# A change to a kernel

A Trainium2 kernel in raw Bass. Each change is traced through the code before it is run; then its result is given, and at the end why.

## The inputs

From the reference program:

~~~python
kernel_name = 'mk_conv_attn_hybrid_d2_conv_nchw256_r2_79b051'
~~~

The reference program's inputs, by name, type and shape:

~~~text
x: float32 [16, 128, 32, 32]
L0_conv_dw0_w: float32 [128, 1, 3, 3]
L0_conv_dw0_bn: float32 [4, 128]
L0_conv_ffn0_w1: float32 [256, 128]
L0_conv_ffn0_bn1: float32 [4, 256]
L0_conv_ffn0_w2: float32 [128, 256]
L0_conv_ffn0_bn2: float32 [4, 128]
L0_conv_qkv_w: float32 [4, 64, 32]
L0_conv_qkv_bn: float32 [4, 4, 64]
L0_conv_qdw_w: float32 [64, 1, 5, 5]
L0_conv_qdw_bn: float32 [4, 64]
L0_conv_attn_bias: float32 [4, 49]
L0_conv_proj_w: float32 [128, 128]
L0_conv_proj_bn: float32 [4, 128]
L0_conv_dw1_w: float32 [128, 1, 3, 3]
L0_conv_dw1_bn: float32 [4, 128]
L0_conv_ffn1_w1: float32 [256, 128]
L0_conv_ffn1_bn1: float32 [4, 256]
L0_conv_ffn1_w2: float32 [128, 256]
L0_conv_ffn1_bn2: float32 [4, 128]
L1_attn_ln_gamma: float32 [128]
L1_attn_ln_beta: float32 [128]
L1_attn_Wq: float32 [128, 128]
L1_attn_bq: float32 [128]
L1_attn_Wk: float32 [128, 128]
L1_attn_bk: float32 [128]
L1_attn_Wv: float32 [128, 128]
L1_attn_bv: float32 [128]
L1_attn_Wpos: float32 [128, 128]
L1_attn_u_bias: float32 [4, 32]
L1_attn_v_bias: float32 [4, 32]
L1_attn_Wout: float32 [128, 128]
L1_attn_bout: float32 [128]
L1_ffn_Wg: float32 [128, 8]
L1_ffn_bg: float32 [8]
L1_ffn_W1: float32 [8, 128, 512]
L1_ffn_b1: float32 [8, 512]
L1_ffn_W2: float32 [8, 512, 128]
L1_ffn_b2: float32 [8, 128]
~~~

## The kernel

This version passes the check below. Parts that the changes do not touch are left out, as marked.

~~~python
from contextlib import ExitStack
import numpy as np
import concourse.bass as bass
from concourse import mybir
F32 = mybir.dt.float32
F32R = mybir.dt.float32r
ALU = mybir.AluOpType
ACT = mybir.ActivationFunctionType
AX = mybir.AxisListType
C = 128
T = 1024
P = 128
TT = T // P
HALF = 512
# ... lines 15 to 17 left out
class Chain:
    def __init__(self, sem, per):
        self.sem, self.per = sem, per
    def begin(self, eng, n):
        self.eng, self.base, self.k = eng, n * self.per, 0
    def step(self, instruction):
        instruction.then_inc(self.sem, 1)
        self.k += 1
        self.eng.wait_ge(self.sem, self.base + self.k)
    def end(self):
        assert self.k == self.per, (self.k, self.per)
# ... lines 29 to 36 left out
def moe_phase(nc, NB, x_dram, out_dram, wg, bg, w1, b1, w2, b2, ident_dram, lower_dram):
# ... lines 38 to 43 left out
    with ExitStack() as ctx:
        def sb(name, shape, dt=F32):
            return ctx.enter_context(nc.sbuf_tensor("moe_" + name, shape, dt))
        def sem(name):
            return ctx.enter_context(nc.semaphore("moe_" + name))
        def psum(name, shape):
            return ctx.enter_context(nc.psum_tensor("moe_" + name, shape, F32))
        ident = sb("ident", [P, P])
# ... lines 52 to 105 left out
        norm_chain = Chain(sem("norm_step"), 3)
        gate_chain = Chain(sem("gate_step"), 9)
# ... lines 108 to 130 left out
        def _(sp):
            sp.dma_start(ident[:], ident_dram).then_inc(weights_loaded, 16)
# ... lines 133 to 190 left out
        def _(act):
# ... lines 192 to 211 left out
            def weigh(n, k, first):
                act.wait_ge(diff_ready, n + 1)
                act.activation(flat(gate[:]), flat(diff[:]), ACT.Exp).then_inc(exp_ready, 1)
# ... lines 215 to 217 left out
        def _(dve):
# ... lines 219 to 235 left out
            def variance(n, k, first):
# ... lines 237 to 239 left out
                dve.tensor_scalar(var[:], total[:], 1.0 / C, 1e-5, ALU.mult, ALU.add).then_inc(var_ready, 1)
            def normalise(n, k, first):
                dve.wait_ge(rstd_ready, n + 1)
                dve.wait_ge(centred, n + 1)
                dve.tensor_tensor(xc[:], xc[:], col_bcast(rstd[:], C), ALU.mult).then_inc(normed, 1)
# ... lines 245 to 279 left out
            def residual(n, k):
                dve.wait_ge(gate_spread[0], 16 * n + 16)
                for half in range(2):
                    part = slice(half * HALF, (half + 1) * HALF)
                    dve.wait_ge(out_done, GROUPS * n + half + 1)
                    dve.tensor_tensor(acc[k][:, part], out_ps[:, half, :], x[k][:, part], ALU.add).then_inc(out_used, 1)
            def add_group(n, k, q):
                e, half = divmod(q, 2)
                part = slice(half * HALF, (half + 1) * HALF)
# ... lines 289 to 295 left out
                dve.tensor_tensor(scaled[:], out_ps[:, half, :], gate_all[:, e, part], ALU.mult).then_inc(out_used, 1)
                dve.wait_ge(out_used, GROUPS * n + 2 + q + 1)
                dve.tensor_tensor(acc[k][:, part], acc[k][:, part], scaled[:], ALU.add).then_inc(summed, 1)
# ... lines 299 to 309 left out
        def _(pe):
            def turn_x(n, k, first):
# ... lines 312 to 314 left out
                for t in range(TT):
                    last = pe.transpose(turn[:, t * P:(t + 1) * P], x[k][:, t * P:(t + 1) * P], ident[:])
                last.then_inc(x_turned, 1)
            def turn_norm(n, k, first):
                pe.wait_ge(normed, n + 1)
                for t in range(TT):
                    last = pe.transpose(turn[:, t * P:(t + 1) * P], xc[:, t, :], ident[:])
                last.then_inc(norm_turned, 1)
            def logits(n, k, first):
# ... lines 324 to 327 left out
                for t in range(TT):
                    cols = slice(t * P, (t + 1) * P)
# ... lines 330 to 332 left out
            def turn_gates(n, k, first):
                pe.wait_ge(gates_ready, n + 1)
                for t in range(TT):
                    last = pe.transpose(turn[0:E, t * P:(t + 1) * P], logit[:, t, :], ident[:])
                last.then_inc(gates_turned, 1)
            def run(n, k, ahead):
                def biases():
                    pe.wait_ge(gateT_ready, n + 1)
                    for half in range(2):
                        part = slice(half * HALF, (half + 1) * HALF)
                        if not (isinstance(n, int) and n == 0):
                            pe.wait_ge(out_used, GROUPS * n + half - 1)
                        pe.matmul(out_ps[:, half, :], b2s[:], gateT[k][:, part], start=True, stop=True).then_inc(out_done, 1)
                def first_product(g):
                    e, half, m = g // (2 * MC), g // MC % 2, g % MC
                    part = slice(half * HALF, (half + 1) * HALF)
                    rows = slice(m * P, (m + 1) * P)
                    pe.wait_ge(gelu_done, CHUNKS * n + max(g - NH + 1, 0))
                    for j, (w, a) in enumerate(((w1h, xnh[k]), (w1l, xnh[k]), (w1h, xnl[k]))):
                        last = pe.matmul(hid_ps[:, g % NH, :], w[:, e, rows], a[:, part], start=(j == 0), stop=(j == 2))
# ... lines 353 to 376 left out
HEADS = 4
DH = C // HEADS
# ... lines 379 to 385 left out
def attention_phase(nc, NB, x_dram, y_dram, gamma, beta, w_qkv, bq, bk, bv, u_bias, v_bias, pos_stack, pos_t,
                    w_out, b_out, ident_dram, rot_dram, keys_dram, masks_dram, heads_dram):
    SCALE = 1.0 / float(np.sqrt(C))
    with ExitStack() as ctx:
        def sb(name, shape, dt=F32):
            return ctx.enter_context(nc.sbuf_tensor("att_" + name, shape, dt))
        def sem(name):
            return ctx.enter_context(nc.semaphore("att_" + name))
        def psum(name, shape):
            return ctx.enter_context(nc.psum_tensor("att_" + name, shape, F32))
        ident = sb("ident", [P, P])
# ... lines 397 to 452 left out
        norm_chain = Chain(sem("norm_step"), 3)
        turned_back = sem("turned_back")
        rot_chain = Chain(sem("rot_step"), 3)
        context_chain = Chain(sem("context_step"), 4)
        block = ctx.enter_context(nc.Block())
        before = {0: ["R0"], 1: ["R1"], 2: ["M1"], 3: ["M2"], 4: ["M3"], 5: ["M4"], 6: ["M6"], 7: ["X"]}
        after = {1: ["M0"], 5: ["M5"], 6: ["M7"]}
        image_items = {(0, 1): "V", (0, 3): "TX", (1, 0): "O", (1, 3): "TN", (2, 0): "Q", (2, 2): "K"}
        first_items = ["TX", "TN", "Q", "K", "R0", "R1"] + [f"M{i}" for i in range(TT)] + ["X"]
# ... lines 462 to 468 left out
        OF_NEXT_IMAGE = ("TX", "TN", "Q", "K")
        FIRST = len(first_items)
        def is_first(n):
            return isinstance(n, int) and n == 0
        def is_last(n):
            return isinstance(n, int) and n == NB - 1
        def number_of(n, name, h=None):
            ahead = order[:order.index((name, h))]
            if is_first(n):
# ... lines 478 to 481 left out
        def prepared_number(n, name):
            return first_items.index(name) if is_first(n) else number_of(n - 1, name)
        left_out = len(OF_NEXT_IMAGE) + 2 + TT + 1
        LAST_O = FIRST - 1 + len(order) * NB - left_out
        def image_loop(eng, prologue, step):
            for number, item in enumerate(first_items):
                prologue(item, number)
            def image(n):
                number = number_of(n, *order[0])
                for h in range(HEADS):
                    for i in range(STEPS):
                        placed = []
                        for names in (before[i], after.get(i, []) + ([image_items[h, i]] if (h, i) in image_items else [])):
                            numbered = []
                            for name in names:
# ... lines 497 to 499 left out
                                if is_first(n) and name == "O":
# ... lines 501 to 512 left out
        def _(sp):
            sp.dma_start(ident[:], ident_dram).then_inc(loaded, 16)
# ... lines 515 to 526 left out
            def load_stack(h):
                rows = slice(h * DH, (h + 1) * DH)
                for j, (a, b) in enumerate(((qh, kh), (ql, kh), (qh, kl))):
                    to = slice(j * DH, (j + 1) * DH)
                    sp.dma_start(raw(qs[to, h, :]), raw(a[rows, :])).then_inc(stack_loaded[h], 16)
                    sp.dma_start(raw(ks[to, h, :]), raw(b[rows, :])).then_inc(stack_loaded[h], 16)
# ... lines 533 to 537 left out
            def image(n):
# ... lines 539 to 541 left out
                if not is_first(n):
# ... lines 543 to 563 left out
        def _(pool):
# ... lines 565 to 583 left out
            def step(n, h, i, before, after):
# ... lines 585 to 588 left out
                pool.tensor_tensor(w[:, a:b], w[:, a:b], w[:, T:T + b - a], ALU.add).then_inc(band_step, 1)
                pool.wait_ge(band_step, J + 1)
                pool.tensor_tensor(w[:, a:b], w[:, a:b], w[:, T + b - a:T + 2 * (b - a)], ALU.add).then_inc(band_done, 1)
                if not (is_first(n) and h == 0 and i == 0):
# ... lines 593 to 598 left out
        def _(act):
# ... lines 600 to 602 left out
            def consume(item, number, image, head):
                if item in ("V", "TN", "Q", "K"):
# ... lines 605 to 609 left out
                elif item == "Q":
                    act.activation(qk[:], scratch[:, 0:T], ACT.Identity, bias=bias_q[:]).then_inc(scratch_read, 1)
                elif item == "K":
# ... lines 613 to 627 left out
            def take_sums(hh):
                act.wait_ge(sums_done, STEPS * hh + STEPS)
                if not is_first(hh):
# ... lines 631 to 633 left out
            def step(n, h, i, before, after):
                J = HEADS * STEPS * n + STEPS * h + i
                act.wait_ge(scores_done, J + 1)
                if not is_first(n) or STEPS * h + i >= 2:
# ... lines 638 to 640 left out
                act.activation(weights[i % 2][:, 0:width], score_ps[:, 0:width], ACT.Exp, scale=SCALE).then_inc(exps_done, 1)
                if not (is_first(n) and h == 0 and i == 0):
                    high_of(J - 1, i - 1, early=is_first(n) and h == 0 and i < 3)
                for item in before:
                    consume(*item)
                if i == 1 and not (is_first(n) and h == 0):
# ... lines 647 to 655 left out
        def _(dve):
            dve.wait_ge(loaded, 17 * 16)
            dve.tensor_copy(identr[:], ident[:])
# ... lines 659 to 665 left out
            low_rows = slice(2 * DH, 3 * DH)
# ... lines 667 to 675 left out
            dve.tensor_scalar(v_less_u[:], head_of[:], vec[:, 6:7], None, ALU.mult).then_inc(split_step, 1)
            dve.tensor_scalar(mask_u[:], head_of[:], vec[:, 5:6], None, ALU.mult).then_inc(split_step, 1)
            dve.wait_ge(split_step, 8)
            dve.tensor_tensor(v_less_u[:], v_less_u[:], mask_u[:], ALU.subtract).then_inc(setup_step, 1)
            dve.tensor_tensor(bias_q[:], vec[:, 2:3], vec[:, 5:6], ALU.add).then_inc(setup_step, 1)
            dve.wait_ge(setup_ps, 1)
            dve.tensor_copy(flat(pos_bias[:]), scratch[:, 0:2 * HEADS])
            dve.tensor_tensor(bias_out[:], scratch[:, 2 * HEADS:2 * HEADS + 1], vec[:, 7:8], ALU.add).then_inc(setup_step, 1)
            dve.wait_ge(setup_step, 5)
            def rotate(half, number, image, head):
                part = slice(half * HALF, (half + 1) * HALF)
                rot_chain.begin(dve, 2 * (HEADS * image + head) + half)
                dve.wait_ge(scratch_filled, number + 1)
                dve.scalar_tensor_tensor(turned[:, 0, :], scratch[:, 0:HALF], pos_bias[:, 0, head:head + 1], cos_t[:, part], ALU.add, ALU.mult)
                ins = dve.scalar_tensor_tensor(turned[:, 1, :], scratch[:, HALF:2 * HALF], pos_bias[:, 1, head:head + 1], sin_t[:, part], ALU.add, ALU.mult)
                ins.then_inc(scratch_read, 1)
                dve.wait_ge(scratch_read, number + 1)
                rot_chain.step(dve.tensor_tensor(rotated_f[:], turned[:, 0, :], turned[:, 1, :], ALU.add))
                rot_chain.step(dve.tensor_copy(rot_h[head % 2][:, part], rotated_f[:]))
                rot_chain.step(dve.tensor_tensor(rot_l[head % 2][:, part], rotated_f[:], raw(rot_h[head % 2][:, part]), ALU.subtract))
                rot_chain.end()
            def consume(item, number, image, head):
# ... lines 698 to 704 left out
                elif item == "TX":
                    norm_chain.begin(dve, image)
                    dve.wait_ge(scratch_filled, number + 1)
                    norm_chain.step(dve.tensor_reduce(total[:], scratch_tiles, AX.X, ALU.add))
                    norm_chain.step(dve.tensor_scalar(mean[:], total[:], 1.0 / C, None, ALU.mult))
# ... lines 710 to 716 left out
                elif item == "O":
                    dve.wait_ge(scratch_filled, number + 1)
                    dve.wait_ge(y_loaded, 16 * image + 16)
                    dve.scalar_tensor_tensor(y[:], scratch[:, 0:T], bias_out[:], y[:], ALU.add, ALU.add).then_inc(scratch_read, 1)
            def variance(n):
                dve.wait_ge(squared, n + 1)
                norm_chain.step(dve.tensor_reduce(total[:], sq[:], AX.X, ALU.add))
                norm_chain.end()
                dve.tensor_scalar(var[:], total[:], (1.0 + 1e-5) / C, 1e-10, ALU.mult, ALU.add).then_inc(var_ready, 1)
            def normalise(n):
                dve.wait_ge(rstd_ready, n + 1)
                dve.tensor_tensor(xc[:], xc[:], col_bcast(rstd[:], C), ALU.mult).then_inc(normed, 1)
# ... lines 729 to 733 left out
            def split_q(n):
                dve.wait_ge(scratch_read, prepared_number(n, "Q") + 1)
                if not is_first(n):
# ... lines 737 to 740 left out
            def split_k(n):
                dve.wait_ge(scratch_read, prepared_number(n, "K") + 1)
# ... lines 743 to 745 left out
            def divide_sums(hh, h, stage):
                low = slice(DH, 2 * DH)
                if stage == 0:
                    context_chain.begin(dve, hh)
# ... lines 750 to 755 left out
                elif stage == 2:
                    context_chain.step(dve.tensor_tensor(sums_rest[:], sums_rest[:], sums[0:DH, :], ALU.add))
                    context_chain.end()
                else:
                    dve.wait_ge(turned_back, hh + 1)
                    dve.tensor_tensor(context[h * DH:(h + 1) * DH, :], sums_rest[:], recip_all[:], ALU.mult).then_inc(context_ready, 1)
            def prologue(item, number):
# ... lines 763 to 768 left out
                elif item == "Q":
                    split_q(0)
                elif item == "K":
                    split_k(0)
            later = {(0, 5): variance, (0, 7): normalise, (1, 4): split_z, (2, 1): split_q, (2, 3): split_k}
            def step(n, h, i, before, after):
# ... lines 775 to 778 left out
                if 2 <= i < 6 and not (is_first(n) and h == 0):
# ... lines 780 to 787 left out
        def _(pe):
# ... lines 789 to 804 left out
            def by_bank(a, b):
                while a < b:
                    end = min(b, (a // HALF + 1) * HALF)
                    yield a, end
                    a = end
            def scores(h, i):
                keys = slice(i * P, (i + 1) * P)
# ... lines 812 to 816 left out
                stacked = ks[:, h, keys]
# ... lines 818 to 820 left out
                for kt, r in ((keys_h, rh), (keys_h, rl), (keys_l, rh)):
                    for c, d in by_bank(a, T):
                        products.append((c, d, kt[:, 0, keys], r[:, c:d]))
                    for c, d in by_bank(0, a):
                        products.append((c, d, kt[:, 1, keys], r[:, c + 1:d + 1]))
                    products.append((nxt, nxt + b - a, kt[:, 1, keys], r[:, a + 1:b + 1]))
# ... lines 827 to 830 left out
            def maxima(h, i):
                tile = slice(i * P, (i + 1) * P)
                after_tile = slice(i * P + 1, (i + 1) * P + 1)
# ... lines 834 to 848 left out
            def fill(item, number, image, head):
                pe.wait_ge(scratch_read, number)
                if item == "TX":
                    pe.wait_ge(x_loaded, 16 * image + 16)
                    for t in range(TT):
                        last = pe.transpose(scratch[:, t * P:(t + 1) * P], x[:, t * P:(t + 1) * P], ident[:])
                elif item == "TN":
                    pe.wait_ge(normed, image + 1)
                    for t in range(TT):
                        last = pe.transpose(scratch[:, t * P:(t + 1) * P], xc[:, t, :], ident[:])
                elif item in ("Q", "K"):
                    pe.wait_ge(z_low, image + 1)
                    w = 0 if item == "Q" else 1
# ... lines 862 to 866 left out
                elif item[0] == "R":
                    part = slice(int(item[1]) * HALF, (int(item[1]) + 1) * HALF)
                    pe.wait_ge(stack_loaded[head], 96 * (image + 1))
                    last = total_up(scratch, [(s * HALF, (s + 1) * HALF, posw[:, head, s, :], qs[0:3 * DH, head, part])
# ... lines 871 to 877 left out
                elif item == "X":
                    for t in range(TT):
                        last = pe.transpose(scratch[0:1, t * P:(t + 1) * P], neg_max[:, t:t + 1], ident[:])
# ... lines 881 to 885 left out
            def sum_values(n, h, i):
                J = HEADS * STEPS * n + STEPS * h + i
                pe.wait_ge(weights_ready, J + 1)
                if i == 0:
                    if h == 0:
                        pe.wait_ge(scratch_read, number_of(n, "V") + 1)
                    if not (is_first(n) and h == 0):
                        pe.wait_ge(sums_read, HEADS * n + h)
                both = vals[:, i, h, :, :].rearrange("p a d -> p (a d)")
                for part in (weights_h[i % 2], weights_l[i % 2]):
                    for c in (0, HALF):
                        last = pe.matmul(sum_ps[0:3 * DH, c:c + HALF], both, part[:, c:c + HALF],
                                         start=(i == 0 and part is weights_h[i % 2]), stop=(i == STEPS - 1 and part is weights_l[i % 2]))
                last.then_inc(sums_done, 1)
            def step(n, h, i, before, after):
                J = HEADS * STEPS * n + STEPS * h + i
                if not (is_first(n) and h == 0 and i == 0):
# ... lines 903 to 915 left out
                elif not is_first(n):
                    sum_values(n - 1, HEADS - 1, STEPS - 2 + i)
                for item in after:
                    fill(*item)
            image_loop(pe, lambda item, number: fill(item, number, 0, 0), step)
            for i in (STEPS - 2, STEPS - 1):
                sum_values(NB - 1, HEADS - 1, i)
            fill("O", LAST_O, NB - 1, 0)
SIDE = 32
WS = 7
NW = 5
WIN = WS * WS
WINDOWS = NW * NW
# ... lines 929 to 934 stand in the diff
AT_WINDOW_SCALE = 0.25
def conv_phase(nc, NB, x_dram, y_dram, bn_dram, taps_dram, qtaps_dram, ffn_in_dram, ffn_out_dram, qk_dram, v_dram,
               proj_dram, bias_dram, group_dram, ident_dram):
    with ExitStack() as ctx:
        def sb(name, shape, dt=F32):
            return ctx.enter_context(nc.sbuf_tensor("conv_" + name, shape, dt))
        def sem(name):
            return ctx.enter_context(nc.semaphore("conv_" + name))
        ident, group = sb("ident", [P, P]), sb("group", [P, P])
        bnp = sb("bnp", [P, 4, len(BN)])
        scale, shift, root = (sb(s, [P, len(BN)]) for s in ("scale", "shift", "root"))
        minus_half = sb("minus_half", [P, len(BN)])
        taps, qtaps = sb("taps", [P, 2, 9]), sb("qtaps", [P, 25])
        w_in, w_out = sb("w_in", [P, 2, 2 * C]), sb("w_out", [P, 2, 2, C])
        w_qk, w_v, w_proj = sb("w_qk", [P, 4, C]), sb("w_v", [P, 2, 64]), sb("w_proj", [P, C])
        bias = sb("bias", [P, HEADS * WIN])
        x, xo = sb("x", [P, T]), sb("xo", [P, T])
        stats, squares, parts = sb("stats", [P, 2, 6]), sb("squares", [P, 4]), sb("parts", [P, 2])
        gm, gsq, gshift = (sb(s, [P, 2]) for s in ("gm", "gsq", "gshift"))
        gvar, grstd = sb("gvar", [P, 1]), sb("grstd", [P, 1])
        xp = sb("xp", [P, SIDE + 2, SIDE + 2])
        x1 = sb("x1", [P, T])
        hidden = sb("hidden", [P, 2, T])
        branch = sb("branch", [P, T])
# ... lines 959 to 964 stand in the diff
        score = sb("score", [P, SLOTS, HEADS * WIN])
        most, total, recip = (sb(s, [P, SLOTS * HEADS]) for s in ("most", "total", "recip"))
        prob = sb("prob", [P, SLOTS, HEADS, 64])
        probT = sb("probT", [P, 2 * SLOTS, P])
        mixed = sb("mixed", [P, WINDOWS * WIN])
        projected = sb("projected", [P, WINDOWS, WIN])
        x3 = sb("x3", [P, SIDE + 2, SIDE + 2])
        x4 = sb("x4", [P, T])
        branch4 = sb("branch4", [P, T])
        y = sb("y", [P, T])
        zero = [xp[:], x2[:], x3[:], qp[:], q[:, SLOTS * QROW:], keys[0][:], keys[1][:], values[:], prob[:], gshift[:, 1:2]]
        ZEROED, LOADED = len(zero), 11 * 16
        NT = 4
        tile = [ctx.enter_context(nc.psum_tensor(f"conv_tile{r}", [P, 2 * HALF], F32)) for r in range(NT)]
        loaded, const_set, zeroed, root_ready, fold_step, folded = (
            sem(s) for s in ("loaded", "const_set", "zeroed", "root_ready", "fold_step", "folded"))
        tile_filled = [sem(f"tile{r}_filled") for r in range(NT)]
# ... lines 982 to 1000 stand in the diff
        assert len(main_items) % NT == 0 and FIRST % NT == 0
        def is_first(n):
            return isinstance(n, int) and n == 0
        def is_last(n):
            return isinstance(n, int) and n == NB - 1
        def items_of(n):
            return [m for m in main_items if not (is_first(n) and m in F1) and not (is_last(n) and m in NEXT)]
        def place(n, item):
            if n is None:
                at, whole = first_items.index(item), 0
            else:
                skipped = 0 if is_first(n) else len(F1)
                at, whole = FIRST - skipped + items_of(n).index(item), len(main_items) // NT * n
            return at % NT, whole + at // NT
        LAST_F1 = FIRST - len(F1) + len(main_items) * (NB - 1) + len(items_of(NB - 1))
# ... lines 1016 to 1026 left out
        def bank_cols(j):
            return j // 10 * HALF + j % 10 * WIN
# ... lines 1029 to 1034 left out
        def _(sp):
            for to, of in ((ident[:], ident_dram), (group[:], group_dram), (bnp[:], bn_dram), (taps[:], taps_dram),
                           (qtaps[:], qtaps_dram), (w_in[:], ffn_in_dram), (w_out[:], ffn_out_dram), (w_qk[:], qk_dram),
                           (w_v[:], v_dram), (w_proj[:], proj_dram), (bias[:], bias_dram)):
                sp.dma_start(to, of).then_inc(loaded, 16)
# ... lines 1040 to 1043 left out
            def turn(n):
# ... lines 1045 to 1047 left out
                if not is_first(n):
# ... lines 1049 to 1052 left out
        def used(eng, where):
            eng.wait_ge(tile_used[where[0]], where[1] + 1)
        def filled(eng, where):
            eng.wait_ge(tile_filled[where[0]], where[1] + 1)
        def prepared(n, item):
            return place(None, item) if is_first(n) else place(n - 1, item)
        def last_ffn(n, item):
            return last_place(item) if is_last(n) else place(n + 1, item)
        @block.gpsimd
        def _(pool):
# ... lines 1063 to 1069 left out
            def add_branch(n):
                used(pool, prepared(n, "F0c"))
                if not is_first(n):
                    pool.wait_ge(x3_ready, n)
                pool.tensor_tensor(x2[:, 0:SIDE, 0:SIDE], image(branch), image(x1), ALU.add).then_inc(x2_ready, 1)
            def add_last(n):
                used(pool, last_ffn(n, "F1c"))
                if not is_first(n):
                    pool.wait_ge(stored, 16 * n)
                pool.tensor_tensor(y[:], branch4[:], x4[:], ALU.add).then_inc(y_step, 1)
                pool.wait_ge(y_step, n + 1)
                pool.wait_ge(xo_loaded, 16 * n + 16)
                pool.tensor_tensor(y[:], y[:], xo[:], ALU.add).then_inc(y_ready, 1)
# ... lines 1083 to 1086 left out
            def turn(n):
                if not is_first(n):
# ... lines 1089 to 1094 left out
        def _(act):
# ... lines 1096 to 1098 left out
            def batch_norm(where, out, source, name, func=ACT.Identity, rows=slice(0, P), last=True):
                ins = act.activation(out, source, func, bias=col(shift, name)[rows, :], scale=col(scale, name)[rows, :])
                if last:
                    ins.then_inc(tile_used[where[0]], 1)
            def ffn(where, number, out):
                for j, item in enumerate("abc"):
                    at = where(f"F{number}{item}")
                    filled(act, at)
# ... lines 1107 to 1110 left out
            def ffn0(n):
                if not is_first(n):
                    act.wait_ge(x2_ready, n)
                ffn(lambda item: prepared(n, item), 0, branch)
            def ffn1(n):
                if not is_first(n):
                    act.wait_ge(y_step, n)
                ffn(lambda item: last_ffn(n, item), 1, branch4)
            def turn(n):
                act.wait_ge(x2_ready, n + 1)
                for row in range(NW):
                    cut = x2[:, row * WS:(row + 1) * WS, :].rearrange("p r (w c) -> p w r c", w=NW)
                    ins = act.activation(xw[:, row * NW:(row + 1) * NW, :].rearrange("p w (r c) -> p w r c", r=WS), cut, ACT.Copy)
# ... lines 1124 to 1131 stand in the diff
                    batch_norm(at, inside[:, s:s + k, 0:WS, :], source, "q", last=(s > 0))
                for g in range(2):
                    at = place(n, f"K{g}")
                    filled(act, at)
                    for h in range(HEADS):
                        rows = slice(h * DH, (h + 1) * DH)
                        for s, k in ((0, 10), (10, SLOTS - 10)):
# ... lines 1139 to 1144 stand in the diff
                    first, k = 16 * v, min(16, WINDOWS - 16 * v)
                    for low in range(2):
                        rows = slice(64 * low, 64 * low + WIN)
                        source = tile[at[0]][rows, 0:k * 64].rearrange("p (w a d) -> p w a d", w=k, a=2)
                        ins = act.activation(values[rows, first:first + k, :, low * DH:(low + 1) * DH], source, ACT.Copy)
# ... lines 1150 to 1157 stand in the diff
                    filled(act, at)
                    act.activation(flat(probT[:, 8 * j:8 * j + k, :]), tile[at[0]][:, 0:k * P], ACT.Copy).then_inc(tile_used[at[0]], 1)
                for name, out, bn, func in (("A", mixed, "value", ACT.Relu), ("P", projected, "proj", ACT.Identity)):
                    for j, (first, k) in enumerate(((0, 20), (20, WINDOWS - 20))):
                        at = place(n, f"{name}{j}")
                        filled(act, at)
                        banks = [(w, min(10, k - w)) for w in range(0, k, 10)]
                        for w, kk in banks:
                            to = out[:, first + w:first + w + kk, :] if name == "P" else out[:, (first + w) * WIN:(first + w + kk) * WIN]
                            source = tile[at[0]][:, bank_cols(w):bank_cols(w) + kk * WIN]
                            if name == "P":
                                to = flat(to)
                            batch_norm(at, to, source, bn, func, last=(w == banks[-1][0]))
# ... lines 1171 to 1174 left out
        def _(dve):
# ... lines 1176 to 1178 left out
            dve.tensor_scalar(root[:], bnp[:, 3, :], EPS, None, ALU.add).then_inc(fold_step, 1)
            dve.wait_ge(root_ready, 1)
            dve.tensor_tensor(scale[:], bnp[:, 0, :], root[:], ALU.mult).then_inc(fold_step, 1)
            dve.wait_ge(fold_step, 2)
            dve.tensor_tensor(shift[:], bnp[:, 2, :], scale[:], ALU.mult).then_inc(fold_step, 1)
            dve.wait_ge(fold_step, 3)
            dve.tensor_tensor(shift[:], bnp[:, 1, :], shift[:], ALU.subtract).then_inc(fold_step, 1)
            for j, name in enumerate(("dw0", "dw1")):
                dve.tensor_scalar(taps[:, j, :], taps[:, j, :], col(scale, name), None, ALU.mult).then_inc(fold_step, 1)
            dve.wait_ge(fold_step, 6)
            dve.tensor_scalar(taps[:, :, 4:5], taps[:, :, 4:5], 1.0, None, ALU.add).then_inc(fold_step, 1)
# ... lines 1190 to 1199 stand in the diff
                    if j == 0:
# ... lines 1201 to 1207 stand in the diff
                chain.end()
            def moments_of(n):
                moment_chain.begin(dve, n)
                dve.wait_ge(x_loaded, 16 * n + 16)
                for c in range(2):
                    ins = dve.bn_stats(stats[:, c, :], x[:, c * HALF:(c + 1) * HALF])
                moment_chain.step(ins)
                quarters = flat(stats[:]).rearrange("p (q k) -> p q k", k=3)
                means, deviations = quarters[:, :, 1], quarters[:, :, 2]
                moment_chain.step(dve.tensor_tensor(squares[:], means, means, ALU.mult))
                moment_chain.step(dve.scalar_tensor_tensor(squares[:], deviations, 4.0 / T, squares[:], ALU.mult, ALU.add))
                moment_chain.end()
                dve.tensor_reduce(parts[:, 0:1], means, AX.X, ALU.add)
                dve.tensor_reduce(parts[:, 1:2], squares[:], AX.X, ALU.add).then_inc(moments_ready, 1)
            def group_norm(n):
                group_chain.begin(dve, n)
                at = prepared(n, "G")
                filled(dve, at)
                dve.tensor_copy(gm[:], tile[at[0]][:, 0:2]).then_inc(tile_used[at[0]], 1)
                used(dve, at)
                group_chain.step(dve.tensor_tensor(gsq[:, 0:1], gm[:, 0:1], gm[:, 0:1], ALU.mult))
                group_chain.step(dve.tensor_tensor(gsq[:, 1:2], gm[:, 1:2], gsq[:, 0:1], ALU.subtract))
                dve.tensor_scalar(gvar[:], gsq[:, 1:2], EPS, None, ALU.add).then_inc(gvar_ready, 1)
                dve.wait_ge(grstd_ready, n + 1)
                group_chain.step(dve.scalar_tensor_tensor(gshift[:, 0:1], gm[:, 0:1], -1.0, grstd[:], ALU.mult, ALU.mult))
                group_chain.end()
                dve.tensor_scalar(xp[:, 1:SIDE + 1, 1:SIDE + 1], image(x), grstd[:], gshift[:, 0:1], ALU.mult, ALU.add).then_inc(xp_ready, 1)
                dve.wait_ge(xp_ready, n + 1)
                if not is_first(n):
                    dve.wait_ge(x2_ready, n)
                convolve(conv0_chain, n, image(x1), xp, taps[:, 0, :], 3, SIDE, SIDE, "dw0", x1_ready)
# ... lines 1239 to 1245 stand in the diff
                    filled(dve, at)
                    k = min(4, SLOTS - 4 * j)
                    for s in range(0, k, 2):
                        kk = min(2, k - s)
                        source = tile[at[0]][:, s // 2 * HALF:s // 2 * HALF + kk * HEADS * WIN].rearrange("p (s m) -> p s m", s=kk)
                        ins = dve.scalar_tensor_tensor(score[:, 4 * j + s:4 * j + s + kk, :], source, AT_WINDOW_SCALE,
                                                       bias[:].unsqueeze(1).to_broadcast([P, kk, HEADS * WIN]), ALU.mult, ALU.add)
                    ins.then_inc(tile_used[at[0]], 1)
                for j in range(4):
                    used(dve, place(n, f"S{j}"))
                by_head = score[:].rearrange("p s (h m) -> p (s h) m", h=HEADS)
                softmax_chain.step(dve.tensor_reduce(most[:], by_head, AX.X, ALU.max))
                dve.tensor_tensor(by_head, by_head, col_bcast(most[:], WIN), ALU.subtract).then_inc(shifted, 1)
                if not is_last(n):
                    moments_of(n + 1)
                dve.wait_ge(exps_ready, n + 1)
                weights = prob[:].rearrange("p s h m -> p (s h) m")[:, :, 0:WIN]
                softmax_chain.step(dve.tensor_reduce(total[:], weights, AX.X, ALU.add))
                softmax_chain.step(dve.reciprocal(recip[:], total[:]))
                softmax_chain.step(dve.tensor_tensor(weights, weights, col_bcast(recip[:], WIN), ALU.mult))
                softmax_chain.end()
                if not is_last(n):
                    group_norm(n + 1)
                for j in range(2):
                    used(dve, place(n, f"P{j}"))
                for row in range(NW):
                    k = min(WS, SIDE - row * WS)
                    for first, windows, width in ((0, NW - 1, WS), (NW - 1, 1, SIDE - (NW - 1) * WS)):
                        def cut(t, border):
                            part = t[:, border + row * WS:border + row * WS + k, border + first * WS:border + first * WS + windows * width]
                            return part.rearrange("p r (w c) -> p r w c", w=windows)
                        w = row * NW + first
                        add = projected[:, w:w + windows, :].rearrange("p w (r c) -> p r w c", r=WS)[:, 0:k, :, 0:width]
                        ins = dve.tensor_tensor(cut(x3, 1), cut(x2, 0), add, ALU.add)
                ins.then_inc(x3_ready, 1)
                dve.wait_ge(x3_ready, n + 1)
                if not is_first(n):
# ... lines 1283 to 1289 left out
        def _(pe):
            pe.wait_ge(loaded, LOADED)
            pe.wait_ge(zeroed, ZEROED)
            def begin(where):
                pe.wait_ge(tile_used[where[0]], where[1])
                return tile[where[0]]
            def ffn(where, number, source):
                for j in range(2):
                    at = where(f"F{number}{'ab'[j]}")
                    to = begin(at)
                    for c in (0, HALF):
                        last = pe.matmul(to[:, c:c + HALF], w_in[:, number, j * C:(j + 1) * C], source[:, c:c + HALF], start=True, stop=True)
                    last.then_inc(tile_filled[at[0]], 1)
                at = where(f"F{number}c")
                to = begin(at)
                for j in range(2):
                    used(pe, where(f"F{number}{'ab'[j]}"))
                for c in (0, HALF):
                    for j in range(2):
                        last = pe.matmul(to[:, c:c + HALF], w_out[:, number, j, :], hidden[:, j, c:c + HALF], start=(j == 0), stop=(j == 1))
                last.then_inc(tile_filled[at[0]], 1)
            def moments_mean(n):
                at = prepared(n, "G")
                to = begin(at)
                pe.wait_ge(moments_ready, n + 1)
                pe.matmul(to[:, 0:2], group[:], parts[:], start=True, stop=True).then_inc(tile_filled[at[0]], 1)
# ... lines 1316 to 1321 left out
            def by_windows(to, products):
                begun = set()
                for w, first, count, slot in products:
                    while count:
                        k = min(count, 10 - slot % 10)
                        last = pe.matmul(to[:, bank_cols(slot):bank_cols(slot) + k * WIN], w, flat(xw[:, first:first + k, :]),
                                         start=slot // 10 not in begun, stop=True, skip_group_check=True)
                        begun.add(slot // 10)
                        first, slot, count = first + k, slot + k, count - k
                return last
            def prologue():
                moments_mean(0)
                ffn0(0)
            def turn(n):
                pe.wait_ge(xw_ready, n + 1)
                at = place(n, "Q")
                last = by_windows(begin(at), [(w_qk[:, 0, :], 0, SLOTS, 0), (w_qk[:, 1, :], SLOTS, WINDOWS - SLOTS, 0)])
                last.then_inc(tile_filled[at[0]], 1)
                for g in range(2):
                    at = place(n, f"K{g}")
# ... lines 1342 to 1347 stand in the diff
                    for j in range(min(16, WINDOWS - 16 * v)):
                        for low in range(2):
                            last = pe.matmul(to[64 * low:64 * low + WIN, 64 * j:64 * j + 64], xw[:, 16 * v + j, :], w_v[:, low, :], start=True, stop=True)
# ... lines 1351 to 1369 stand in the diff
                for j in range(4):
                    at = place(n, f"T{j}")
                    to = begin(at)
                    for t in range(min(8, 2 * SLOTS - 8 * j)):
                        slot, pair = divmod(8 * j + t, 2)
                        last = pe.transpose(to[:, t * P:(t + 1) * P], prob[:, slot, 2 * pair:2 * pair + 2, :].rearrange("p h m -> p (h m)"), ident[:])
                    last.then_inc(tile_filled[at[0]], 1)
                for v in range(2):
                    used(pe, place(n, f"V{v}"))
                for j in range(4):
                    used(pe, place(n, f"T{j}"))
                for j, (first, k) in enumerate(((0, 20), (20, WINDOWS - 20))):
                    at = place(n, f"A{j}")
                    to = begin(at)
                    for w in range(k):
                        group_of, slot = divmod(first + w, SLOTS)
                        for pair in range(2):
                            last = pe.matmul(to[64 * pair:64 * pair + 64, bank_cols(w):bank_cols(w) + WIN], values[:, first + w, pair, :],
                                             probT[:, 2 * slot + pair, 64 * group_of:64 * group_of + WIN], start=True, stop=True)
                    last.then_inc(tile_filled[at[0]], 1)
                for j, (first, k) in enumerate(((0, 20), (20, WINDOWS - 20))):
                    at = place(n, f"P{j}")
                    to = begin(at)
                    used(pe, place(n, f"A{j}"))
                    for w in range(0, k, 10):
                        kk = min(10, k - w)
                        last = pe.matmul(to[:, bank_cols(w):bank_cols(w) + kk * WIN], w_proj[:],
                                         mixed[:, (first + w) * WIN:(first + w + kk) * WIN], start=True, stop=True)
                    last.then_inc(tile_filled[at[0]], 1)
# ... lines 1399 to 1401 left out
def tables():
    rate = np.repeat(np.exp(np.arange(0, C, 2) * (-np.log(10000.0) / C)), 2)[:, None]
    place = np.arange(T)[None, :]
    odd = (np.arange(C) % 2)[:, None]
    angle = (T - 1 - place) * rate
    rot = np.stack([np.cos(angle), np.sin(angle) * (2 * odd - 1)])
    keys = np.stack([np.where(odd, np.cos(m * rate), np.sin(m * rate)) for m in (place, place - T)])
# ... lines 1409 to 1414 left out
    return {name: np.ascontiguousarray(a.astype(np.float32)) for name, a in
            (("heads", np.arange(C)[:, None] // DH == np.arange(HEADS)[None, :]), ("rot", rot), ("keys", keys), ("masks", masks), ("lower", lower), ("ident", np.eye(P)))}
# ... lines 1417 to 1421 left out
def window_bias(attn_bias):
    places = [(r, c) for r in range(WS) for c in range(WS)]
    offsets = {}
    index = np.array([[offsets.setdefault((abs(a - c), abs(b - d)), len(offsets)) for c, d in places] for a, b in places])
    out = np.zeros((2, 64, HEADS, WIN), np.float32)
    out[:, :WIN] = attn_bias[:, index].transpose(1, 0, 2)
    return out.reshape(P, HEADS * WIN)
def conv_layout(v):
# ... lines 1430 to 1434 left out
    rows = np.array([[h * DH + c for c in range(kd)] for h in range(HEADS)])
    qkv = get("qkv_w")
    qk = np.zeros((C, 4, C), np.float32)
    for kind in range(2):
        for g in range(2):
            for h in range(HEADS):
                block = qkv[h, kind * kd:(kind + 1) * kd, :]
                qk[from_x[h * DH:(h + 1) * DH][:, None], 2 * kind + g, (rows[h] + g * kd)[None, :]] = block.T
# ... lines 1443 to 1447 left out
    def put(name, params, at=slice(0, C)):
# ... lines 1449 to 1454 left out
    qkv_bn, qdw = get("qkv_bn"), get("qdw_w").reshape(HEADS, kd, 25)
    qtaps = np.zeros((C, 25), np.float32)
    for h in range(HEADS):
        put("value", qkv_bn[h, :, 2 * kd:], slice(h * dv, (h + 1) * dv))
        for g in range(2):
            at = rows[h] + g * kd
            put("q", qkv_bn[h, :, :kd], at)
            put(("k_first", "k_second")[g], qkv_bn[h, :, kd:2 * kd], at)
            put("qdw", get("qdw_bn").reshape(4, HEADS, kd)[:, h], at)
            qtaps[at] = qdw[h]
# ... lines 1465 to 1468 left out
    return dict(bn=bn, taps=taps, qtaps=qtaps, ffn_in=ffn_in, ffn_out=ffn_out, qk=qk, value=value.reshape(C, 2, 64),
                proj=get("proj_w").T, window_bias=window_bias(get("attn_bias")), group=group)
def program(nc, NB, a, out):
    after_conv = nc.dram_tensor("after_conv", [NB, C, T], F32, kind="Internal").ap()
    after_attention = nc.dram_tensor("after_attention", [NB, C, T], F32, kind="Internal").ap()
    conv_phase(nc, NB, a["x"], after_conv, a["bn"], a["taps"], a["qtaps"], a["ffn_in"], a["ffn_out"], a["qk"], a["value"],
               a["proj"], a["window_bias"], a["group"], a["ident"])
    attention_phase(nc, NB, after_conv, after_attention, a["gamma"], a["beta"], a["w_qkv"], a["bq"], a["bk"], a["bv"],
                    a["u_bias"], a["v_bias"], a["pos_stack"], a["pos_rows"], a["w_out"], a["b_out"], a["ident"], a["rot"],
                    a["keys"], a["masks"], a["heads"])
    moe_phase(nc, NB, after_attention, out, a["wg"], a["bg"], a["w1"], a["b1"], a["w2"], a["b2"], a["ident"], a["lower"])
# ... lines 1480 to 1503 left out
~~~

## The check

Each version is built for the chip and then run in the instruction-level simulator with its race detector on. The run must end, and the outputs must be finite and agree with the reference within bounds. A version can fail by a data race, a semaphore race, a deadlock, NaN or inf, wrong values, a read of memory that it has not written, or a refusal by the build. The simulator fills memory that was never written with NaN and refuses most reads of bytes that still belong to an earlier tile.

## Change 1, to the kernel above

~~~diff
--- before.py
+++ after.py
@@ -929,6 +929,7 @@
 SLOTS = (WINDOWS + 1) // 2
 PITCH = WS + 2
 QROW = PITCH * WS
+QTAPS_PE = 11
 EPS = 1e-5
 BN = ("dw0", "ffn0_in0", "ffn0_in1", "ffn0_out", "q", "k_first", "k_second", "value", "qdw", "proj",
       "dw1", "ffn1_in0", "ffn1_in1", "ffn1_out")
@@ -959,6 +960,7 @@
         x2 = sb("x2", [P, NW * WS, NW * WS])
         xw = sb("xw", [P, WINDOWS, WIN])
         qp = sb("qp", [P, SLOTS * PITCH + 4, WS + 4])
+        tap_products = sb("tap_products", [P, QTAPS_PE, P])
         q = sb("q", [P, SLOTS * QROW + 2])
         keys = [sb(f"keys{g}", [P, SLOTS, HEADS, WIN]) for g in range(2)]
         values = sb("values", [P, WINDOWS, 2, 64])
@@ -982,19 +984,20 @@
         tile_used = [sem(f"tile{r}_used") for r in range(NT)]
         x_loaded, moments_ready, gvar_ready, grstd_ready, xp_ready, x1_ready = (
             sem(s) for s in ("x_loaded", "moments_ready", "gvar_ready", "grstd_ready", "xp_ready", "x1_ready"))
-        x2_ready, xw_ready, q_ready, shifted, exps_ready = (
-            sem(s) for s in ("x2_ready", "xw_ready", "q_ready", "shifted", "exps_ready"))
+        x2_ready, xw_ready, shifted, exps_ready = (
+            sem(s) for s in ("x2_ready", "xw_ready", "shifted", "exps_ready"))
         x3_ready, x4_ready, xo_loaded, y_step, y_ready, stored = (
             sem(s) for s in ("x3_ready", "x4_ready", "xo_loaded", "y_step", "y_ready", "stored"))
         moment_chain = Chain(sem("moment_step"), 3)
         group_chain = Chain(sem("group_step"), 3)
         conv0_chain = Chain(sem("conv0_step"), 8)
         conv1_chain = Chain(sem("conv1_step"), 8)
-        qconv_chain = Chain(sem("qconv_step"), 24)
+        qconv_chain = Chain(sem("qconv_step"), 25 - QTAPS_PE)
         softmax_chain = Chain(sem("softmax_step"), 4)
         block = ctx.enter_context(nc.Block())
         first_items = ["G", "F0a", "F0b", "F0c"]
-        main_items = (["Q", "K0", "K1", "V0", "V1"] + ["F1a", "F1b", "F1c"] + [f"S{j}" for j in range(4)] + ["G"]
+        main_items = (["Q", "K0", "K1"] + [f"C{j}" for j in range(4)] + [f"S{j}" for j in range(4)] + ["V0", "V1"]
+                      + ["F1a", "F1b", "F1c"] + ["G"]
                       + [f"T{j}" for j in range(4)] + ["A0", "A1", "P0", "P1", "F0a", "F0b", "F0c"])
         FIRST, F1 = len(first_items), ("F1a", "F1b", "F1c")
         NEXT = ("G", "F0a", "F0b", "F0c")
@@ -1124,8 +1127,6 @@
                 ins.then_inc(xw_ready, 1)
                 at = place(n, "Q")
                 filled(act, at)
-                if not is_first(n):
-                    act.wait_ge(q_ready, n)
                 inside = qp[:, 2:2 + SLOTS * PITCH, 2:2 + WS].rearrange("p (s r) c -> p s r c", r=PITCH)
                 for s, k in ((0, 10), (10, SLOTS - 10)):
                     source = tile[at[0]][:, bank_cols(s):bank_cols(s) + k * WIN].rearrange("p (s r c) -> p s r c", s=k, r=WS)
@@ -1139,6 +1140,8 @@
                             source = tile[at[0]][rows, bank_cols(s):bank_cols(s) + k * WIN].rearrange("p (s m) -> p s m", s=k)
                             batch_norm(at, keys[g][rows, s:s + k, h, :], source, ("k_first", "k_second")[g], rows=rows,
                                        last=(h == HEADS - 1 and s > 0))
+                act.wait_ge(shifted, n + 1)
+                act.activation(prob[:, :, :, 0:WIN], score[:].rearrange("p s (h m) -> p s h m", h=HEADS), ACT.Exp).then_inc(exps_ready, 1)
                 for v in range(2):
                     at = place(n, f"V{v}")
                     filled(act, at)
@@ -1150,8 +1153,6 @@
                     ins.then_inc(tile_used[at[0]], 1)
                 if not is_first(n):
                     ffn1(n - 1)
-                act.wait_ge(shifted, n + 1)
-                act.activation(prob[:, :, :, 0:WIN], score[:].rearrange("p s (h m) -> p s h m", h=HEADS), ACT.Exp).then_inc(exps_ready, 1)
                 for j in range(4):
                     at = place(n, f"T{j}")
                     k = min(8, 2 * SLOTS - 8 * j)
@@ -1190,10 +1191,14 @@
             dve.tensor_scalar(qtaps[:], qtaps[:], col(scale, "qdw"), None, ALU.mult).then_inc(fold_step, 1)
             dve.wait_ge(fold_step, 8)
             dve.wait_ge(zeroed, ZEROED)
+            of_channel = qtaps[:, 25 - QTAPS_PE:25].unsqueeze(2).to_broadcast([P, QTAPS_PE, P])
+            dve.tensor_tensor(tap_products[:], ident[:].unsqueeze(1).to_broadcast([P, QTAPS_PE, P]), of_channel, ALU.mult)
             dve.tensor_copy(gshift[:, 0:1], gshift[:, 1:2]).then_inc(folded, 1)
             def convolve(chain, n, out, source, weights, taps_a_side, rows, width, bn, ready):
                 chain.begin(dve, n)
                 steps = [(dy, dx) for dy in range(taps_a_side) for dx in range(taps_a_side)]
+                if ready is None:
+                    steps = steps[:chain.per]
                 for j, (dy, dx) in enumerate(steps):
                     shifted_in = source[:, dy:dy + rows, dx:dx + width]
                     tap = weights[:, j:j + 1]
@@ -1201,7 +1206,7 @@
                         ins = dve.tensor_scalar(out, shifted_in, tap, col(shift, bn), ALU.mult, ALU.add)
                     else:
                         ins = dve.scalar_tensor_tensor(out, shifted_in, tap, out, ALU.mult, ALU.add)
-                    if j == len(steps) - 1:
+                    if ready is not None and j == len(steps) - 1:
                         ins.then_inc(ready, 1)
                     else:
                         chain.step(ins)
@@ -1239,7 +1244,12 @@
             def turn(n):
                 used(dve, place(n, "Q"))
                 convolve(qconv_chain, n, q[:, 0:SLOTS * QROW].rearrange("p (r c) -> p r c", c=WS), qp, qtaps[:], 5,
-                         SLOTS * PITCH, WS, "qdw", q_ready)
+                         SLOTS * PITCH, WS, "qdw", None)
+                for j in range(4):
+                    at = place(n, f"C{j}")
+                    filled(dve, at)
+                    part = slice(4 * j * QROW, min(4 * j + 4, SLOTS) * QROW)
+                    dve.tensor_tensor(q[:, part], q[:, part], tile[at[0]][:, 0:part.stop - part.start], ALU.add).then_inc(tile_used[at[0]], 1)
                 softmax_chain.begin(dve, n)
                 for j in range(4):
                     at = place(n, f"S{j}")
@@ -1342,6 +1352,29 @@
                     first = SLOTS * g
                     last = by_windows(begin(at), [(w_qk[:, 2 + g, :], first, min(SLOTS, WINDOWS - first), 0)])
                     last.then_inc(tile_filled[at[0]], 1)
+                used(pe, place(n, "Q"))
+                for j in range(4):
+                    at = place(n, f"C{j}")
+                    to = begin(at)
+                    rows, end = 4 * j * PITCH, min(4 * j + 4, SLOTS) * PITCH
+                    for t in range(QTAPS_PE):
+                        dy, dx = divmod(25 - QTAPS_PE + t, 5)
+                        last = pe.matmul(to[:, 0:(end - rows) * WS], tap_products[:, t, :], qp[:, rows + dy:end + dy, dx:dx + WS],
+                                         start=(t == 0), stop=(t == QTAPS_PE - 1))
+                    last.then_inc(tile_filled[at[0]], 1)
+                for g in range(2):
+                    used(pe, place(n, f"K{g}"))
+                for j in range(4):
+                    at = place(n, f"S{j}")
+                    to = begin(at)
+                    used(pe, place(n, f"C{j}"))
+                    for s in range(min(4, SLOTS - 4 * j)):
+                        slot = 4 * j + s
+                        c = s // 2 * HALF + s % 2 * HEADS * WIN
+                        for g in range(2):
+                            last = pe.matmul(to[64 * g:64 * g + 64, c:c + HEADS * WIN], q[:, slot * QROW:slot * QROW + 64],
+                                             keys[g][:, slot, :, :].rearrange("p h m -> p (h m)"), start=True, stop=True)
+                    last.then_inc(tile_filled[at[0]], 1)
                 for v in range(2):
                     at = place(n, f"V{v}")
                     to = begin(at)
@@ -1351,19 +1384,6 @@
                     last.then_inc(tile_filled[at[0]], 1)
                 if not is_first(n):
                     ffn1(n - 1)
-                pe.wait_ge(q_ready, n + 1)
-                for g in range(2):
-                    used(pe, place(n, f"K{g}"))
-                for j in range(4):
-                    at = place(n, f"S{j}")
-                    to = begin(at)
-                    for s in range(min(4, SLOTS - 4 * j)):
-                        slot = 4 * j + s
-                        c = s // 2 * HALF + s % 2 * HEADS * WIN
-                        for g in range(2):
-                            last = pe.matmul(to[64 * g:64 * g + 64, c:c + HEADS * WIN], q[:, slot * QROW:slot * QROW + 64],
-                                             keys[g][:, slot, :, :].rearrange("p h m -> p (h m)"), start=True, stop=True)
-                    last.then_inc(tile_filled[at[0]], 1)
                 if not is_last(n):
                     moments_mean(n + 1)
                 pe.wait_ge(softmax_chain.sem, 4 * n + 4)
~~~

### Trace

1. The hunks, in order.
   - `QTAPS_PE = 11` is a new constant.
   - `tap_products` is a new SBUF tensor, [128, 11, 128] fp32.
   - `q_ready` is removed. `qconv_chain` goes from 24 to 14 steps. `main_items` gains C0..C3, moves S before V, and keeps F1 before G.
   - ACT drops its `q_ready` wait before writing `qp`.
   - ACT's `shifted` wait and Exp move ahead of V and `ffn1`.
   - DVE writes `tap_products` in setup. `convolve` accepts `ready is None`, both in its step list and at its last instruction.
   - DVE's `turn` convolves 14 taps, then adds C0..C3 from PSUM into `q`.
   - PE gains the C products. The S products move before V and wait on C items instead of `q_ready`. The old S block goes.

2. Space. `tap_products` takes 11*128*4 = 5632 bytes per partition. The largest tensors printed are `keys` 20384, `prob` 13312, `probT` 13312, `values` 12800 and `score` 10192. Adding the rest gives about 160 KiB, against about 208 KiB usable. No problem of space.

3. Item numbering. `main_items` has 3+4+4+2+3+1+4+4+3 = 28 entries, and 28 % 4 = 0. Image 0 drops three F1 items and occupies 4..28. Image 1 starts at 4-3+28 = 29. In image 0, Q is 4 (tile 0), K0 5, K1 6, C0 7 (tile 3), C1 8 (tile 0), C2 9, C3 10, S0 11 (tile 3), S1 12, S2 13, S3 14, V0 15. PE issues Q, K, C, S, V, F1, G, T in that order, so the counts agree.

4. Does ACT waiting on `shifted` before V lock up? `shifted` needs S0..S3. S0..S3 need the tiles of C0..C3, which DVE frees, and C0..C3 need K1, Q and earlier tiles, which ACT frees before the Exp. Nothing there needs V. V then needs the S tiles, freed by DVE before `shifted`. No cycle.

5. `tap_products` before first use. Its writer follows `fold_step` 8, whose increments are root, scale, shift, shift, two taps, the centre tap and qtaps: eight if those printed are all of them, and qtaps is the last. The next DVE instruction increments `folded`. PE reads the buffer after `used(pe, place(n, "Q"))`, which ACT's batch norm raises. ACT's start lines are left out, though its batch norm depends on the folded scale and shift. DVE inputs are SBUF, broadcast by step 0, both starting at partition 0. The printed lines show no failure.

6. The C matmul shapes. For j=0, rows=0 and end=36, so 36*7 = 252 columns in one 512-column bank. For j=3, rows=108 and end=117, giving 63 columns. The greatest `qp` row bound is 117+4 = 121, exactly its height, and dx goes up to 4, so column bound 11 fits. Taps 14..24 give dy,dx = (2,4)..(4,4), while `steps[:14]` covers 0..13. The taps are complete and disjoint. The start flag opens each group in its own bank.

7. Is `qp` overwritten early in image n+1, now that the `q_ready` wait is gone? ACT already passed `shifted >= n+1` in image n. DVE raised that after its 14 convolution steps and after the C additions, which waited for PE's C products. Both readers of `qp` are finished. That closes it. `keys` closes alike, since the S products precede `shifted`.

8. Is `q` overwritten by the next convolution while S reads it? DVE waited `filled` on S0..S3 of image n first. Closed. `prob` is rewritten by Exp only after ACT has waited on T of the previous image, so PE's transposes are done. `score` is read by Exp after the `shifted` wait, and DVE rewrites it only after `exps_ready`. Both close.

9. Convolution tail on DVE. With `ready is None`, the last of the 14 steps goes through `chain.step`, so k = 14 = per and DVE has waited for it. The C0 addition thus reads settled `q`. The four additions write parts 0:252, 252:504, 504:756 and 756:819, disjoint among themselves. PSUM widths are 252, 252, 252, 63, with one PSUM input each.

10. Now the S products against these parts. PE waits `used(pe, place(n, f"C{j}"))` inside the j loop, so S0 waits for C0 only. Its own `begin` waits for tile 3, whose last holder is also C0. The stationary operand is `q[:, slot * QROW:slot * QROW + 64]`, 64 columns at a pitch of 63. Slot 0 reads 0:64 and slot 2 reads 126:190, both within part 0. Slot 3 reads 189:253, and column 252 is the first element of part C1. The read crosses by one fp32.

11. Does anything order that read with DVE's C1 addition, which writes `q[:, 252:504]` in place? The addition needs `filled(C1)`, which PE raised before S0, so it may start as soon as C0's addition is issued past. PE's S0 needs only C0's `tile_used[3]`. The `used` waits on K0 and K1 bring in ACT, whose K work does not wait for DVE's C1. DVE waits on S0's `filled` only after all four C additions, so nothing holds C1 back until S0 has read. Neither direction has an edge. The Trainium skill's overview says the engines run in parallel and synchronize only through semaphores, and that unsynced concurrent access is a real hazard.

12. Middle and last trips. S1's slot 7 reads 441:505, touching 504 in C2's part with only C1 waited for. S2's slot 11 reads 693:757, touching 756 in C3's part. S3's slot 12 reads 756:820, where 819 is the zeroed tail, so it is clean. The removed `pe.wait_ge(q_ready, n + 1)` covered the whole of `q` and goes with the old block. Column 63 only feeds output row 63, beyond the 49 window positions, so the useful numbers would not change, yet the bytes are still read while being written.

13. Weighing. Numbering, space, tap split and the `qp` reuse hold. The read of `q` columns 252, 504 and 756 by S0, S1 and S2 against DVE's next in-place addition is unordered in every image. A race detector should report it in image 0, before values matter. The forecast is a data race on `q` between PE and DVE.

Verdict before the run: it fails with a data race (chance of passing: 6 in 100).

### Result

The version failed with a data race.

~~~text
RaceCondition: Single-core race (core 0)
READ(conv_q) without proper synchronization with prior op WRITE(conv_q) which is DVE instruction #57, but this READ is only synchronized with DVE instructions through #56.
Prior Instruction I-494 : DVE TensorTensor wait:S[conv_tile0_filled]>=3 out=[dt.float32@conv_q_set+252:[[821, 128], [1, 252]]] in=[dt.float32@conv_q_set+252:[[821, 128], [1, 252]], dt.float32@conv_tile0_set:[[1024, 128], [1, 252]]] op=AluOpType.add  update:S[conv_tile0_used]++1
Current Instruction I-1025 :  PE Matmult out=[dt.float32@conv_tile3_set+708:[[1024, 64], [1, 196]]] in=[dt.float32@conv_keys0_set+588:[[2548, 128], [1, 196]], dt.float32@conv_q_set+189:[[821, 128], [1, 64]]] start_tensor_calc=True stop_tensor_calc=True tile_size=(128, 64) tile_position=(0, 0) 
Prior Instruction Traceback:
  File 
~~~

## Trying a fix

Steps 10 to 12 found this fault. `I-494` is C1's addition from `q` column 252; `I-1025` is slot 3's read from 189, into `tile3`. A repair can make S0, S1 and S2 wait for the next part too; `begin` already covers their own.

~~~diff
--- before.py
+++ after.py
@@ -1368,5 +1368,5 @@
                     at = place(n, f"S{j}")
                     to = begin(at)
-                    used(pe, place(n, f"C{j}"))
+                    used(pe, place(n, f"C{min(j + 1, 3)}"))
                     for s in range(min(4, SLOTS - 4 * j)):
                         slot = 4 * j + s
~~~

S0, S1 and S2 now wait for C1, C2 and C3, while `begin` on the same tile holds each S item for its own C item. Columns 252, 504 and 756 are then settled. DVE's four additions need only products PE issued earlier, so no cycle arises, and no count or space changes. What remains is a later fault hidden by this one, perhaps in left-out lines; the printed reuse of `qp`, `keys` and `prob` looks ordered. Chance of passing: 88 in 100.

The patched version passed the check.

The pass confirms that the detector now finds the crossing reads ordered; the patched version was not run on a chip. The patch cures the fault. The wait stands before the slot loop, so the first three slots of S0, S1 and S2, which stay within their own part, wait for the next part too; only the fourth slot needs it. It gives up the overlap of S0 to S2 with the next part's addition, and keeps the rest of the change. Waiting for all four C items before the S loop would also serve, with more order than needed.

## Why change 1 failed

The deciding rule, from the Trainium skill's overview, is that engines synchronize only through semaphores. Before the change, `pe.wait_ge(q_ready, n + 1)` covered all of `q`.

On a chip the read is just as unordered. By the code, though, the 64th column feeds only row 63 of each half, and `probT` uses 49 columns per half, so outputs would likely be unharmed (not run).

The trace in hindsight. Steps 10 and 11 decided it, and both hold. Step 5 relied partly on ACT start lines that are left out, while the eight `fold_step` increments it counted are printed and match the wait for 8; the patched version shows no fault there. Its pass also supports the closings on space, numbering, `qp` reuse and deadlock in the simulator. The crossings at 504 and 756, step 12, are not in the message; the waits for C2 and C3 in the patched version cover them.

To carry over. When one wait for a whole buffer is split into waits per part, compare each read's full extent, padding columns included, with the part boundaries; a 64-column read at a pitch of 63 reaches into the next part.
